# A change to a kernel

A Trainium2 kernel in raw Bass for eight cores. Each change is traced through the code before it is run; then its result is given, and at the end why.

## The inputs

From the reference program:

~~~python
kernel_name = 'mk_sandwich_d1_jaxref_1024_862c37'
def setup_inputs(seed: int = 0):
    np.random.seed(seed)
    _w = jnp.asarray
    def _L0_attn_setup():
        import jax, jax.numpy as jnp
        import numpy as np
        B, T = (4, 4096)
        D_MODEL, N_HEADS = (1024, 16)
        N_SINKS, WINDOW = (4, 512)
        D_HEAD = D_MODEL // N_HEADS
        key = jax.random.key(seed)
        k1, k2, k3, k4, k5 = jax.random.split(key, 5)
        s = D_MODEL ** (-0.5)
        x = jax.random.normal(k1, (B, T, D_MODEL), dtype=jnp.float32)
        Wq = jax.random.normal(k2, (D_MODEL, D_MODEL), dtype=jnp.float32) * s
        Wk = jax.random.normal(k3, (D_MODEL, D_MODEL), dtype=jnp.float32) * s
        Wv = jax.random.normal(k4, (D_MODEL, D_MODEL), dtype=jnp.float32) * s
        Wo = jax.random.normal(k5, (D_MODEL, D_MODEL), dtype=jnp.float32) * s
        return {'x': x, 'Wq': Wq, 'Wk': Wk, 'Wv': Wv, 'Wo': Wo}
    _L0_attn_in = _L0_attn_setup()
    def _L0_ffn_setup():
        import jax, jax.numpy as jnp
        import numpy as np
        def _bitlinear(x, w_latent):
            scale = jax.lax.stop_gradient(jnp.clip(jnp.mean(jnp.abs(w_latent), axis=1, keepdims=True), 1e-05, None))
            tern = jnp.clip(jnp.round(w_latent / scale), -1.0, 1.0)
            w = w_latent + jax.lax.stop_gradient(tern - w_latent)
            return x @ (w * scale).T
        key = jax.random.key(seed)
        ks = jax.random.split(key, 6)
        dim, hidden, rank = (1024, 4096, 16)
        B, S = (4, 4096)
        x = jax.random.normal(ks[0], (B, S, dim), dtype=jnp.float32)
        w_fc = 0.02 * jax.random.normal(ks[1], (hidden, dim), dtype=jnp.float32)
        w_proj = 0.02 * jax.random.normal(ks[2], (dim, hidden), dtype=jnp.float32)
        u = 0.02 * jax.random.normal(ks[3], (hidden, rank), dtype=jnp.float32)
        v = 0.02 * jax.random.normal(ks[4], (rank, dim), dtype=jnp.float32)
        fast_b = jax.random.normal(ks[5], (rank, rank), dtype=jnp.float32)
        gate = jnp.float32(0.05)
        return {'x': x, 'fast_b': fast_b, 'w_fc': w_fc, 'w_proj': w_proj, 'u': u, 'v': v, 'gate': gate}
    _L0_ffn_in = _L0_ffn_setup()
    _d = {
        "L0_attn_x": _L0_attn_in["x"],
        "L0_attn_Wq": _L0_attn_in["Wq"],
        "L0_attn_Wk": _L0_attn_in["Wk"],
        "L0_attn_Wv": _L0_attn_in["Wv"],
        "L0_attn_Wo": _L0_attn_in["Wo"],
        "L0_ffn_fast_b": _L0_ffn_in["fast_b"],
        "L0_ffn_w_fc": _L0_ffn_in["w_fc"],
        "L0_ffn_w_proj": _L0_ffn_in["w_proj"],
        "L0_ffn_u": _L0_ffn_in["u"],
        "L0_ffn_v": _L0_ffn_in["v"],
        "L0_ffn_gate": _L0_ffn_in["gate"],
    }
    _x0 = _d["L0_attn_x"]
    _d["L0_attn_x"] = jax.random.normal(jax.random.fold_in(jax.random.key(seed), 1), (2, 16384, 1024), dtype=_x0.dtype)
    del _x0
    return _d
~~~

## The kernel

This version passes the check below. Parts that the changes do not touch are left out, as marked.

~~~python
import numpy as np
from contextlib import ExitStack
import concourse.bass as bass
import concourse.mybir as mybir
from concourse.bass_utils import run_bass_kernel_spmd
F32 = mybir.dt.float32
BF16 = mybir.dt.bfloat16
FP8 = mybir.dt.float8e4
AF = mybir.ActivationFunctionType
ALU = mybir.AluOpType
AX = mybir.AxisListType
B, T, D = 2, 16384, 1024
HF, R = 4096, 16
NH, DH, SINKS, WIN, CTX = 16, 64, 4, 512, 516
# ... lines 15 to 19 left out
TOK = NIN + NACT
EPS = 1e-5
NEG = -1.0e9
TT = 512
NTILE = TOK // TT
NSUB = TT // 128
NI = TOK // 128
ROWB = TOK - 256
DCN = D // 128
HCN = HF // 128
OCN = D // 128
NFU = HF // 128
NPU = OCN * 4
# ... lines 33 to 53 stand in the diff
    t_x = DI("x", [TOK, D])
    t_ctx = DI("ctx", [CN, D])
# ... lines 56 to 71 left out
    with ExitStack() as octx:
        sbuf = lambda n, s, dt: octx.enter_context(nc.sbuf_tensor(n, s, dt))
        s_fc = sbuf("Sfc", [128, DCN * HF], BF16)
        s_pj = sbuf("Spj", [128, HCN * D], FP8)
        hsc2 = sbuf("hsc2", [128, NFU], F32)
        oscb = sbuf("oscb", [128, D], F32)
        cvec = sbuf("cvecs", [128, 8], F32)
        identb = sbuf("identb", [128, 128], BF16)
        identf = sbuf("identf", [128, 128], F32)
        r2 = sbuf("r2", [128, HCN * TT], BF16)
        xnT = sbuf("xnT", [128, DCN * TT], BF16)
        xs = [sbuf(f"xs{i}", [128, D], F32) for i in range(2)]
        xn = [sbuf(f"xn{i}", [128, D], BF16) for i in range(2)]
        rpp = [sbuf(f"rpp{i}", [128, TT], F32) for i in range(2)]
# ... lines 86 to 93 left out
        wsum = sbuf("wsum", [128, NUNIT], F32)
        thr = sbuf("thr", [128, NFU + OCN], F32)
# ... lines 96 to 114 stand in the diff
            wsl = [asb(f"wsl{i}", [128, DCN * 256], BF16) for i in range(2)]
            QA = asb("QA", [128, 256], BF16)
# ... lines 117 to 136 left out
            with ExitStack() as kctx:
                ksb = lambda n, s, dt: kctx.enter_context(
                    nc.sbuf_tensor(n, s, dt))
# ... lines 140 to 145 left out
        fcb = [octx.enter_context(nc.psum_tensor(f"fcb{i}", [128, 512], F32))
               for i in range(3)]
        pjp = octx.enter_context(nc.psum_tensor("pjp", [128, 1024], F32))
        xp = octx.enter_context(nc.psum_tensor("xp", [128, 1024], F32))
# ... lines 150 to 157 stand in the diff
        us3 = v3(us, R)
        xnT3 = v3(xnT, TT)
        eps_p = cvec[:, 3:4]
# ... lines 161 to 166 stand in the diff
        OT3 = OT[:, 0:DCN * NACT].rearrange("p (c t) -> p c t", t=NACT)
# ... lines 168 to 182 stand in the diff
        d_tr = [sem(f"d_tr{i}") for i in range(3)]
        d_xs = [sem("d_xs0"), sem("d_xs1")]
        d_xt = [sem("d_xt0"), sem("d_xt1")]
        d_xr = [sem("d_xr0"), sem("d_xr1")]
# ... lines 187 to 197 left out
        a_abs = sem("a_abs")
# ... lines 199 to 201 left out
        a_ut = sem("a_ut")
# ... lines 203 to 211 stand in the diff
        v_lst = sem("v_lst")
# ... lines 213 to 223 left out
        v_mx = sem("v_mx")
# ... lines 225 to 235 left out
        p_fc = sem("p_fc")
        a_rl = sem("a_rl")
        v_r2 = sem("v_r2")
        a_r2 = sem("a_r2")
        p_pj = sem("p_pj")
        v_x1 = sem("v_x1")
        a_x1 = sem("a_x1")
        v_xn = sem("v_xn")
        p_xt = sem("p_xt")
        a_xt = sem("a_xt")
        v_y = sem("v_y")
# ... lines 247 to 251 left out
        a_own = sem("a_own")
# ... lines 253 to 273 stand in the diff
                if i == NI - 1:
                    sync.dma_start(dst[:], t_xa[0:128, :]).then_inc(landed,
                                                                    16)
                    return
# ... lines 278 to 297 stand in the diff
                sync.wait_ge(v_out, i + 1)
                sync.dma_start(t_out[i * 128:(i + 1) * 128, :], yy[i % 2][:]
                               ).then_inc(d_out[i % 2], 16)
                if i + 2 < NI:
# ... lines 302 to 309 stand in the diff
                    else:
                        sync.wait_ge(v_pad, 1)
                    sync.dma_start_transpose(
                        PT[:].rearrange("p (c t) -> p c t", t=128), Pb[:]
                    ).then_inc(d_pt, 16)
# ... lines 315 to 319 left out
            sync.dma_start(x0[0], t_x[256:384, :]).then_inc(d_x0[0], 16)
            wload(3)
            sync.dma_start(us[:], t_u[:, :]).then_inc(d_us, 16)
            sync.dma_start(x0[1], t_x[384:512, :]).then_inc(d_x0[1], 16)
            for n in range(4, 7):
                wload(n)
            sync.dma_start(identf[:], t_id[:, :]).then_inc(d_idf, 16)
# ... lines 327 to 354 stand in the diff
                        after_norm2(i + s)
# ... lines 356 to 359 left out
        def _(gp):
            def rows(g):
                if g > 0:
                    gp.wait_ge(v_lnr, g)
# ... lines 364 to 366 left out
            def weights(m, src):
# ... lines 368 to 374 stand in the diff
            rows(1)
# ... lines 376 to 380 left out
            for q in range(4):
                gp.wait_ge(p_k, 2 * q + 2)
                weights(3 * q + 2, piece(t_wv, q))
                gp.wait_ge(p_q, q + 1)
                weights(3 * q + 3, piece(t_wk, q + 1) if q < 3 else
                        piece(t_wo, 0))
                gp.wait_ge(p_v, 2 * q + 2)
# ... lines 388 to 397 left out
            gp.dma_start(t_xa[0:128, :], yA).then_inc(d_xaw, 16)
            gp.wait_ge(v_att, 2)
            gp.dma_start(t_xa[128:129, :], yB[:]).then_inc(d_xaw, 16)
        @block.tensor
        def _(te):
            def turn(i):
                te.wait_ge(v_xn, i + 1)
                if i > 0:
                    te.wait_ge(a_xt, i)
                if i == 2:
                    te.wait_ge(a_ut, 1)
                for dc in range(DCN):
                    tr = te.transpose(pt[:, dc * 128:dc * 128 + 128],
# ... lines 411 to 429 stand in the diff
                mm.then_inc(p_fc, 1)
            def proj_part(i, half, lo, hi, dst):
                j, s = divmod(i, NSUB)
                for hc in range(lo, hi):
                    if s == 0 and half == 0 and j == 0:
                        te.wait_ge(a_r2, hc + 1)
                    elif s == 0 and half == 0:
# ... lines 437 to 445 stand in the diff
                n = 2 * i + half
# ... lines 447 to 452 stand in the diff
                proj_part(i, half, 0, HCN, pjb[half]).then_inc(p_pj, 1)
            def ut(g):
                te.wait_ge(v_us, g + 1)
                te.wait_ge(a_xt, NSUB if g > 0 else 2)
# ... lines 457 to 463 left out
            def low_rank(n):
# ... lines 465 to 467 left out
                for half in range(2):
                    if n > 0:
                        te.wait_ge(v_lr, 2 * (n - 1) + half + 1)
# ... lines 471 to 485 stand in the diff
                    te.wait_ge(a_rl, HCN)
                if q == 4:
                    te.wait_ge(a_osc, 1)
                te.wait_ge(v_thr, NFU // GRP + q + 1)
# ... lines 490 to 547 left out
            def values(q, k):
                w = wt(3 * q + 2)
                te.wait_ge(a_e, 4 * q + 1)
                for kk in range(2):
                    lo = (2 * k + kk) * 128
                    for dc in range(DCN):
                        mm = te.matmul(
                            xh[1 - k][:, kk * 256:kk * 256 + 256],
                            ctxT3[:, dc, lo:lo + 128],
                            w[:, dc * 256:dc * 256 + 256],
                            start=(dc == 0), stop=(dc == DCN - 1))
                if k == 1:
                    te.wait_ge(a_v, 2 * q + 1)
                    for dc in range(DCN):
                        mm = te.matmul(
                            xh[1][0:SINKS, 0:256], ctxT3[:, dc, CS:CN],
                            w[:, dc * 256:dc * 256 + 256],
                            start=(dc == 0), stop=(dc == DCN - 1))
                mm.then_inc(p_v, 1)
            def scores(h):
# ... lines 568 to 570 left out
                if k > 0:
# ... lines 572 to 578 stand in the diff
                                        (k // 2) * WIN + WIN],
# ... lines 580 to 583 left out
            def weighted(h):
# ... lines 585 to 590 stand in the diff
                    te.matmul(xh[1][r, 128:256],
# ... lines 592 to 597 left out
            def row_scores():
                te.wait_ge(a_e, NH)
                for c in range(DCN):
                    mm = te.matmul(xh[0][0:NH, 0:SINKS],
# ... lines 602 to 617 left out
            def outputs(p):
# ... lines 619 to 628 left out
                for c in range(DCN):
                    mm = te.matmul(xh[1][0:1, cols], OT3[:, c, 128:129],
                                   w[:, c * 256:c * 256 + 256],
                                   start=(c == 0), stop=(c == DCN - 1))
                mm.then_inc(p_wo, 1)
            def attend(t):
                if 1 <= t <= NG:
                    ln_turn(t - 1)
                elif T_QUAD <= t < T_LAST:
                    q, s = divmod(t - T_QUAD, QSTEPS)
                    if s < 2:
                        keys(q, s)
                    elif s == 2:
                        queries(q)
                    elif s in (5, 6):
                        values(q, s - 5)
                    elif s in STEP_S:
                        scores(4 * q + STEP_S[s])
                    elif s in STEP_O:
                        weighted(4 * q + STEP_O[s])
# ... lines 649 to 659 left out
            for half in range(2):
                mm = te.matmul(pjb[half][0:16, :], fbTg[:],
                               vsb[:, half * 512:half * 512 + 512],
                               start=True, stop=True)
            mm.then_inc(p_g, 1)
# ... lines 665 to 670 left out
            turn(3)
# ... lines 672 to 681 stand in the diff
                    ut(n // GRP + 1)
                if n + 3 < NFU:
                    low_rank(n + 3)
                if n > NFU and n % GRP == 3:
                    out_scale((n - NFU) // 4)
# ... lines 687 to 703 stand in the diff
                            attend(fc_step(j, hc))
# ... lines 705 to 713 stand in the diff
            def settled(inst):
# ... lines 715 to 721 left out
            def rstd1(i):
                sc.wait_ge(v_x1, i + 1)
                rstd(rs1[:, i:i + 1], lv1[:, i:i + 1],
                     mv1[:, 2 * i + 1:2 * i + 2]).then_inc(a_x1, 1)
            def rstd2(i):
                sc.wait_ge(v_y2, i + 1)
                rstd(rs2[:, i:i + 1], lv2[:, i:i + 1],
                     mv2[:, 2 * i + 1:2 * i + 2]).then_inc(a_y2, 1)
            def turned(i):
                s = i % NSUB
                sc.wait_ge(p_xt, i + 1)
                sc.activation(xnT3[:, :, s * 128:s * 128 + 128],
                              pt[:].rearrange("p (c t) -> p c t", t=128),
                              AF.Copy).then_inc(a_xt, 1)
            def relu(j, hc):
                n = HCN * j + hc
                if 1 < n < HCN + 2:
                    sc.wait_ge(a_r2, n - 1)
# ... lines 740 to 746 stand in the diff
                sc.wait_ge(a_rl, hc + 1)
# ... lines 748 to 766 stand in the diff
            def ut_copy(g):
                if g > 1:
                    sc.wait_ge(p_lr, 2 * GRP * (g - 1))
                sc.wait_ge(p_ut, g + 1)
                sc.activation(uTs[0:16, (g % 2) * 512:(g % 2) * 512 + 512],
                              pt[0:16, 0:512], AF.Copy).then_inc(a_ut, 1)
# ... lines 773 to 805 left out
            def values(q, k):
                sc.wait_ge(p_v, 2 * q + k + 1)
                cp = sc.activation(Vt[:, k * 512:k * 512 + 512], xh[1 - k],
                                   AF.Copy)
                if k == 1:
                    cp = sc.activation(VS[:, q * 256:q * 256 + 256],
                                       xh[1][0:SINKS, 0:256], AF.Copy)
                cp.then_inc(a_v, 1)
# ... lines 814 to 842 left out
            def outputs(p):
                if p % 2 == 1:
                    cols = slice((p // 2) * 512, (p // 2) * 512 + 512)
                    sc.wait_ge(p_wo, p + 1)
                    sc.activation(yA[:, cols], xh[0], AF.Copy)
# ... lines 848 to 853 stand in the diff
                    if t > 0:
                        ln_turned(t - 1)
                elif t < T_LAST:
                    q, s = divmod(t - T_QUAD, QSTEPS)
                    if s < 2:
                        keys(q, s)
                    elif s == 2:
                        queries(q)
                    elif s in (5, 6):
                        values(q, s - 5)
                    elif s in STEP_S:
                        scores(4 * q + STEP_S[s])
                    elif s in STEP_O:
                        weighted(4 * q + STEP_O[s])
# ... lines 868 to 905 left out
            abssum(5)
# ... lines 907 to 916 stand in the diff
                    out_scale(0)
                if 3 <= n < HCN + 3:
                    relu(0, n - 3)
                    square(n - 3)
# ... lines 921 to 930 stand in the diff
                            rstd2(i - 1)
                        if hc % 4 == 3:
                            attend(fc_step(j, hc))
                for s in range(NSUB):
                    if more and s < 3:
# ... lines 936 to 946 stand in the diff
            own = [0]
            def settled(inst):
                own[0] += 1
# ... lines 950 to 961 stand in the diff
                ve.bn_stats(st6[:, 0:6], rows1(i)[:, 0:512])
                settled(ve.bn_stats(st6[:, 6:12], rows1(i)[:, 512:1024]))
                ve.bn_aggr(mv1[:, 2 * i:2 * i + 2], st6[:]).then_inc(v_x1, 1)
            def apply1(i):
# ... lines 966 to 974 stand in the diff
                stats1(i)
                apply1(i)
            def scaled(i, half):
                n = 2 * i + half
                cols = slice(512 * half, 512 * half + 512)
                if half == 0 and i > 1:
                    ve.wait_ge(d_out[i % 2], 16 * (i // 2))
                if i < NSUB and half == 0:
                    src = held[i]
                    ve.wait_ge(p_early, i + 1)
                else:
                    src = pjb[i % 2] if i < NSUB else pjb[half]
                    ve.wait_ge(p_pj, n + 1)
                ve.tensor_tensor(yy[i % 2][:, cols], src, oscb[:, cols],
                                 ALU.mult).then_inc(v_y, 1)
                ve.wait_ge(v_y, n + 1)
                if half == 0 and i > 0:
                    ve.wait_ge(v_y2, i)
                ve.bn_stats(s2[:, 6 * half:6 * half + 6],
                            yy[i % 2][:, cols]).then_inc(v_st, 1)
            def stats2(i):
                ve.wait_ge(v_st, 2 * i + 2)
                ve.bn_aggr(mv2[:, 2 * i:2 * i + 2], s2[:]).then_inc(v_y2, 1)
            def norm2(i):
                ve.wait_ge(a_y2, i + 1)
                settled(ve.tensor_scalar(yy[i % 2][:], yy[i % 2][:],
                                         mv2[:, 2 * i:2 * i + 1],
                                         rs2[:, i:i + 1],
                                         ALU.subtract, ALU.mult))
            def plus_x(i):
                ve.wait_ge(d_xr[i % 2], 16 * (i // 2 + 1)
                           + (16 if i == NI - 2 else 0))
                ve.tensor_tensor(yy[i % 2][:], yy[i % 2][:], xr[i % 2][:],
                                 ALU.add).then_inc(v_out, 1)
# ... lines 1009 to 1017 stand in the diff
                if g < NFU // GRP:
# ... lines 1019 to 1022 left out
                    ve.tensor_tensor(hsc2[:, c], thr[:, c], thr[:, c],
                                     ALU.mult).then_inc(v_thr, 1)
# ... lines 1025 to 1027 left out
                    ve.tensor_tensor(
# ... lines 1029 to 1032 left out
                        ALU.mult).then_inc(v_us, 1)
                else:
# ... lines 1035 to 1040 left out
                    ve.tensor_scalar(nthr[:, q:q + 1], thr[:, q:q + 1], -1.0,
                                     None, ALU.mult).then_inc(v_thr, 1)
                ve.wait_ge(v_thr, g + 1)
            def cut(n):
                g = n // GRP
# ... lines 1046 to 1054 stand in the diff
                if n < NFU:
                    for half in range(2):
# ... lines 1057 to 1075 stand in the diff
                settled(ve.bn_stats(ast6[0:n, 6:12], src[:, 512:1024]))
                ve.bn_aggr(amv[0:n, 2 * g:2 * g + 2],
# ... lines 1078 to 1108 left out
            def row_scores():
# ... lines 1110 to 1115 left out
                ve.tensor_scalar(nmx[0:NH, 1:2], nmx[0:NH, 0:1], 0.125, None,
                                 ALU.mult).then_inc(v_mx, 1)
                ve.wait_ge(a_e, NH + 1)
                settled(ve.reciprocal(nmx[0:NH, 3:4], nmx[0:NH, 2:3]))
                ve.tensor_scalar(pB[:], sB[:, 4:8], nmx[0:NH, 3:4], None,
                                 ALU.mult).then_inc(v_pn, 1)
            def residual(k, y, x):
# ... lines 1123 to 1126 left out
                settled(ve.tensor_scalar(y, y, amv[0:n, 2 * g:2 * g + 1],
                                         ars[0:n, g:g + 1], ALU.subtract,
                                         ALU.mult))
# ... lines 1130 to 1136 stand in the diff
                    if s in STEP_S:
                        scores(4 * q + STEP_S[s])
                elif t == T_LAST:
                    row_scores()
                elif t == T_NORM:
                    residual(0, yA, xA)
                elif t == T_NORM + 1:
                    residual(1, yB[:], xB)
# ... lines 1145 to 1154 left out
            cut(1)
# ... lines 1156 to 1169 stand in the diff
                            scaled(i - 1, 1)
# ... lines 1171 to 1178 left out
                for s in range(NSUB):
                    if j == 0 and s == 0:
                        ve.wait_ge(a_osc, 2)
                        scaled(0, 0)
                    if more and s < 3:
                        norm1(i + 4 + s)
                        if s == 2:
# ... lines 1186 to 1197 stand in the diff
            scaled(NI - 1, 1)
# ... lines 1199 to 1202 left out
def _stage_inputs(L0_attn_x, Wq, Wk, Wv, Wo, fast_b, w_fc, w_proj, u, v, gate):
# ... lines 1204 to 1209 left out
    shared = {
        "wq": _stw(Wq),
        "wk": _stw(Wk),
# ... lines 1213 to 1219 stand in the diff
        "fbT": np.ascontiguousarray(np.asarray(fast_b, np.float32).T),
        "gate": np.full((R, 1), np.asarray(gate, np.float32), np.float32),
        "cvec": np.tile(np.array([[1.0, 0.5, -0.5, EPS, 2.0, -1.0, 0, 0]],
# ... lines 1223 to 1264 left out
~~~

## The check

Each version is built for the chip and then run in the instruction-level simulator with its race detector on. The run must end, and the outputs must be finite and agree with the reference within bounds. A version can fail by a data race, a semaphore race, a deadlock, NaN or inf, wrong values, a read of memory that it has not written, or a refusal by the build. The simulator fills memory that was never written with NaN and refuses most reads of bytes that still belong to an earlier tile.

## Change 1, to the kernel above

~~~diff
--- before.py
+++ after.py
@@ -33,21 +33,36 @@
 NUNIT = NFU + NPU
 GRP = 4
 NSLOT = 9
-AHEAD = 8
+NRING9 = 49
+SLOT = [n % NSLOT if n < NRING9 else (7, 8, 0, 1, 2, 3)[(n - NRING9) % 6]
+        for n in range(NUNIT)]
+TURN_OF = [SLOT[:n].count(SLOT[n]) for n in range(NUNIT)]
+USERS = [[n for n in range(NUNIT) if SLOT[n] == k] for k in range(NSLOT)]
+AFTER = {n: m for u in USERS for n, m in zip(u, u[1:])}
+XROWS = {11: 0, 13: 1, 15: 2, 17: 3}
+XTURN = 36
+SUMS = [[u for u in range(8, NUNIT)
+         if u - (8 if u < NRING9 else 5) == n] for n in range(NUNIT)]
+CHUNKS = [[] for n in range(NUNIT)]
+for c in range(24):
+    CHUNKS[36 + 3 * c // 4 if c < 16 else 48 + 3 * (c - 16) // 2].append(c)
+LATE = range(24, HCN)
+STATS = {25: 4, 26: 5, 27: 6, 28: 7}
 NG = 6
 GROWS = [128, 128, 128, 128, 128, 5]
 CA, CB, CS, CN = 512, 640, 641, 645
 T_QUAD = NG + 1
-QSTEPS = 17
+QSTEPS = 13
 T_LAST = T_QUAD + 4 * QSTEPS
 T_WO = T_LAST + 3
 T_NORM = T_WO + 4
-STEP_S = {3: 0, 8: 1, 11: 2, 14: 3}
-STEP_O = {7: 0, 10: 1, 13: 2, 16: 3}
+STEP_S = {3: 0, 6: 1, 8: 2, 10: 3}
+STEP_D = {4: 0, 7: 1, 9: 2, 11: 3}
+STEP_O = {7: 0, 9: 1, 11: 2, 12: 3}
 def fc_step(j, hc):
-    return 4 + 16 * (j - 1) + hc // 4
+    return 16 * (j - 2) + hc // 4 - 1
 def proj_step(j, s, half):
-    return s if j == 0 else 4 + 16 * (j - 1) + 8 + 2 * s + half
+    return 16 * (j - 2) + 7 + 2 * s + half
 def build_nc():
     nc = bass.Bass("TRN2", target_bir_lowering=False)
     DI = lambda n, s: nc.dram_tensor(n, s, F32, kind="ExternalInput")
@@ -96,19 +111,23 @@
         nthr = sbuf("nthr", [128, NFU + OCN], F32)
         rthr = sbuf("rthr", [128, NFU], F32)
         xy = [sbuf(f"xy{i}", [128, D], F32) for i in range(4)]
+        with ExitStack() as rctx:
+            r2b = rctx.enter_context(
+                nc.sbuf_tensor("r2b", [128, HCN * TT], BF16))
         with ExitStack() as pctx:
             psb = lambda n, s, dt: pctx.enter_context(nc.sbuf_tensor(n, s, dt))
-            stg = xy + [psb(f"stg{i}", [128, D], F32) for i in range(3)] + xs
-            below = [psb(f"below{i}", [128, D], BF16) for i in range(2)]
-            tern = [psb(f"tern{i}", [128, D], BF16) for i in range(3)]
-            absd = psb("absd", [128, D], BF16)
+            us = psb("us", [128, NFU * R], F32)
+            uTs = psb("uTs", [16, 2 * GRP * 128], BF16)
+            gfold = psb("gfold", [16, D], BF16)
             usd = psb("usd", [128, 2 * GRP * R], BF16)
-            uTs = psb("uTs", [16, 2 * GRP * 128], BF16)
-            us = psb("us", [128, NFU * R], F32)
-            gfold = psb("gfold", [16, D], BF16)
             fbTf = psb("fbTf", [16, R], F32)
             fbTg = psb("fbTg", [16, R], F32)
             gatef = psb("gatef", [16, 1], F32)
+            tern = [psb(f"tern{i}", [128, D], BF16) for i in range(3)]
+            stg = xy + [psb(f"stg{i}", [128, D], F32) for i in range(3)] + xs
+            below = [psb(f"below{i}", [128, D], BF16) for i in range(2)]
+            absd = psb("absd", [128, D], FP8)
+            tern8 = [psb(f"ternp{i}", [128, D], FP8) for i in range(3)]
         with ExitStack() as actx:
             asb = lambda n, s, dt: actx.enter_context(nc.sbuf_tensor(n, s, dt))
             ctxT = asb("ctxT", [128, DCN * CN + 2], BF16)
@@ -150,8 +169,8 @@
         pt = octx.enter_context(nc.psum_tensor("pt", [128, 1024], BF16))
         pjb = [pjp[:, 0:512], pjp[:, 512:1024]]
         xh = [xp[:, 0:512], xp[:, 512:1024]]
+        late = [pjb[0], pjb[1], pt[:].bitcast(F32)]
         held = [xh[0], xh[1], fcb[0][:], fcb[1][:]]
-        tbank = [b.bitcast(BF16) for b in pjb]
         xb = [b.bitcast(BF16) for b in xh]
         v3 = lambda t, w: t[:].rearrange("p (c t) -> p c t", t=w)
         sfc3 = v3(s_fc, HF)
@@ -161,6 +180,10 @@
         vsb = r2[0:16, 4 * D:6 * D].bitcast(F32)
         x0 = [r2[:, 2 * D * k:2 * D * k + 2 * D].bitcast(F32)
               for k in range(2)]
+        xe = [s_pj[:, 4 * D * k:4 * D * k + 4 * D].bitcast(F32)
+              for k in range(NSUB)]
+        xne = [oscb[:, k * D // 2:(k + 1) * D // 2].bitcast(BF16)
+               for k in range(2)]
         xr = xy[0:2]
         yy = xy[2:4]
         ctxT3 = ctxT[:, 0:DCN * CN].rearrange("p (c t) -> p c t", t=CN)
@@ -168,15 +191,18 @@
         yA = ctxT[:, 0:2 * D].bitcast(F32)
         xA = ctxT[:, 2 * D:4 * D].bitcast(F32)
         xB = wsl[0][0:1, :].bitcast(F32)
-        def spj_cols(n):
-            q, k = divmod(n - NFU, 4)
-            return s_pj[:].rearrange("p (c o) -> p c o", o=D)[
-                :, 8 * k:8 * k + 8, q * 128:q * 128 + 128]
+        spj_pair = s_pj[:].bitcast(BF16).rearrange("p (c o) -> p c o", o=D)
+        spj_even = s_pj[:].rearrange("p (c o e) -> p c e o", o=D, e=2)
+        def squares(j):
+            return r2b if j == 1 else r2
+        def xn_of(i):
+            return xne[i - 6] if i in (6, 7) else xn[i % 2][:]
         sem = lambda n: octx.enter_context(nc.semaphore(n))
         d_cst = sem("d_cst")
         d_cv = sem("d_cv")
         d_w = sem("d_w")
         d_us = sem("d_us")
+        d_xe = [sem(f"d_xe{i}") for i in range(NSUB)]
         d_idf = sem("d_idf")
         d_x0 = [sem("d_x00"), sem("d_x01")]
         d_stg = [sem(f"d_stg{i}") for i in range(NSLOT)]
@@ -203,9 +229,7 @@
         v_ab = sem("v_ab")
         p_lr = sem("p_lr")
         v_lr = sem("v_lr")
-        p_un = sem("p_un")
         p_early = sem("p_early")
-        a_ev = sem("a_ev")
         p_osc = sem("p_osc")
         a_osc = sem("a_osc")
         v_zero = sem("v_zero")
@@ -253,21 +277,25 @@
         block = octx.enter_context(nc.Block())
         @block.sync
         def _(sync):
+            def turned(m):
+                if m < NFU:
+                    sync.dma_start_transpose(
+                        sfc3[:, :, m * 128:m * 128 + 128], tern[m % 3][:]
+                    ).then_inc(d_tr[m % 3], 16)
+                else:
+                    q, k = divmod(m - NFU, 4)
+                    sync.dma_start_transpose(
+                        spj_pair[:, 4 * k:4 * k + 4, q * 128:q * 128 + 128],
+                        tern8[m % 3][:].bitcast(BF16)
+                    ).then_inc(d_tr[m % 3], 16)
             def wload(n):
-                m = n - NSLOT
-                if m >= 0:
-                    sync.wait_ge(v_ab, m + 1)
-                    if m < NFU:
-                        sync.dma_start_transpose(
-                            sfc3[:, :, m * 128:m * 128 + 128], tern[m % 3][:]
-                        ).then_inc(d_tr[m % 3], 16)
                 if n < NFU:
                     src = t_wfc[n * 128:(n + 1) * 128, :]
                 else:
                     q, k = divmod(n - NFU, 4)
                     src = t_wpj[q * 128:(q + 1) * 128, k * D:(k + 1) * D]
-                sync.dma_start(stg[n % NSLOT][:], src).then_inc(
-                    d_stg[n % NSLOT], 16)
+                sync.dma_start(stg[SLOT[n]][:], src).then_inc(
+                    d_stg[SLOT[n]], 16)
             def load(dst, i, landed):
                 if i >= NI - 2:
                     sync.wait_ge(d_xaw, 32)
@@ -278,20 +306,22 @@
                 sync.dma_start(dst[:], t_x[i * 128:(i + 1) * 128, :]
                                ).then_inc(landed, 16)
                 if i == NI - 2:
-                    sync.wait_ge(landed, 16 * (i // 2 + (landed is not
-                                                         d_xs[0])))
+                    sync.wait_ge(landed, 16 * (i // 2 - 2 if landed is d_xs[0]
+                                               else i // 2 + 1))
                     sync.dma_start(dst[0:1, :], t_xa[128:129, :]
                                    ).then_inc(landed, 16)
+            def turn(i):
+                s = i % NSUB
+                sync.dma_start_transpose(
+                    xnT3[:, :, s * 128:s * 128 + 128], xn_of(i)
+                ).then_inc(d_xt[i % 2], 16)
             def after_norm1(i):
                 if i >= NI:
                     return
                 sync.wait_ge(v_xn, i + 1)
                 if i % NSUB == 0:
                     sync.wait_ge(p_fc, HCN * (i // NSUB))
-                s = i % NSUB
-                sync.dma_start_transpose(
-                    xnT3[:, :, s * 128:s * 128 + 128], xn[i % 2][:]
-                ).then_inc(d_xt[i % 2], 16)
+                turn(i)
                 if i + 2 < NI:
                     load(xs[i % 2], i + 2, d_xs[i % 2])
             def after_norm2(i):
@@ -302,8 +332,8 @@
                     load(xr[i % 2], i + 2, d_xr[i % 2])
             def attend(t):
                 q, s = divmod(t - T_QUAD, QSTEPS)
-                if 0 <= q < 4 and s in STEP_S:
-                    h = 4 * q + STEP_S[s]
+                if 0 <= q < 4 and s in STEP_D:
+                    h = 4 * q + STEP_D[s]
                     sync.wait_ge(v_pn, h + 1)
                     if h > 0:
                         sync.wait_ge(p_o, h)
@@ -327,28 +357,44 @@
             sync.wait_ge(v_xn, 1)
             wload(7)
             sync.wait_ge(v_xn, 2)
-            for n in range(8, NUNIT):
-                wload(n)
-            sync.wait_ge(v_ab, NUNIT - 2)
-            load(xs[0], 4, d_xs[0])
-            sync.wait_ge(v_ab, NUNIT - 1)
-            load(xs[1], 5, d_xs[1])
-            sync.wait_ge(v_ab, NUNIT)
-            load(xr[0], 0, d_xr[0])
-            load(xr[1], 1, d_xr[1])
+            wload(8)
+            for m in range(NUNIT):
+                sync.wait_ge(v_ab, m + 1)
+                turned(m)
+                if m in AFTER:
+                    wload(AFTER[m])
+                if m in XROWS:
+                    k = XROWS[m]
+                    sync.dma_start(xe[k], t_x[512 + 128 * k:640 + 128 * k, :]
+                                   ).then_inc(d_xe[k], 16)
+                if m == XTURN:
+                    sync.wait_ge(v_xn, 2 * NSUB)
+                    sync.wait_ge(p_fc, HCN)
+                    for k in range(NSUB):
+                        turn(NSUB + k)
+                if m == USERS[7][-1]:
+                    load(xs[0], 8, d_xs[0])
+                if m == USERS[8][-1]:
+                    load(xs[1], 9, d_xs[1])
+                if m == USERS[1][-1]:
+                    load(xr[1], 1, d_xr[1])
+                if m == USERS[0][-1]:
+                    load(xr[0], 0, d_xr[0])
             for j in range(NTILE):
                 i = NSUB * j
+                if j > 1:
+                    attend(fc_step(j, 3))
                 if j > 0:
-                    attend(fc_step(j, 3))
                     after_norm2(i - 1)
+                if j > 1:
                     for hc in range(7, HCN, 4):
                         attend(fc_step(j, hc))
                 for s in range(NSUB):
-                    if s < 3:
+                    if j > 0 and s < 3:
                         after_norm1(i + 4 + s)
                         if s == 2:
                             after_norm1(i + 7)
-                    if j > 0:
+                    if j > 1:
                         attend(proj_step(j, s, 0))
                         attend(proj_step(j, s, 1))
                     if s < 3:
@@ -368,7 +414,7 @@
                 gp.dma_start(wsl[m % 2][:], src).then_inc(d_wt[m % 2], 16)
             piece = lambda t, q: t[q * 128:(q + 1) * 128, :]
             gp.dma_start(identb[:], t_id[:, :]).then_inc(d_cst, 16)
-            gp.wait_ge(p_un, NPU)
+            gp.wait_ge(p_pj, 4 * NSUB)
             rows(0)
             gp.dma_start(mask[:], t_mw[:, :]).then_inc(d_msk, 16)
             gp.dma_start(msB[:], t_ms[:, :]).then_inc(d_msk, 16)
@@ -411,19 +457,23 @@
                                       xn[i % 2][:, dc * 128:dc * 128 + 128],
                                       identb[:])
                 tr.then_inc(p_xt, 1)
+            def rows_in(j):
+                te.wait_ge(d_xt[0], 32 * j)
+                te.wait_ge(d_xt[1], 32 * j)
             def fc(j, hc):
                 n = HCN * j + hc
-                if 2 < n < HCN + 3:
-                    te.wait_ge(a_rl, n - 2)
-                elif n > 2:
+                if j == 0:
+                    if n > 2:
+                        te.wait_ge(a_rl, n - 2)
+                    te.wait_ge(d_tr[hc % 3], 16 * (hc // 3 + 1))
+                elif n - 3 >= HCN:
                     te.wait_ge(v_r2, n - 2 - HCN)
-                if j == 0:
-                    te.wait_ge(d_tr[hc % 3], 16 * (hc // 3 + 1))
-                if j == 1 and hc < 3:
-                    te.wait_ge((a_osc, v_y, v_y)[hc], (2, 5, 7)[hc])
+                if j == 2 and hc < 3:
+                    te.wait_ge((v_y, a_osc, v_y)[hc], (7, 2, 5)[hc])
+                bank = late[hc % 3] if j == 1 else fcb[n % 3][:, 0:TT]
                 for dci in range(DCN):
                     mm = te.matmul(
-                        fcb[n % 3][:, 0:TT],
+                        bank,
                         s_fc[:, dci * HF + hc * 128:dci * HF + hc * 128 + 128],
                         xnT[:, dci * TT:(dci + 1) * TT],
                         start=(dci == 0), stop=(dci == DCN - 1))
@@ -437,9 +487,10 @@
                         te.wait_ge(v_r2, HCN * (j - 1) + hc + 1)
                     mm = te.matmul(
                         dst,
-                        r2[:, hc * TT + s * 128:hc * TT + s * 128 + 128],
-                        s_pj[:, hc * D + half * 512:
-                             hc * D + half * 512 + 512],
+                        squares(j)[:, hc * TT + s * 128:
+                                   hc * TT + s * 128 + 128],
+                        spj_even[:, hc // 2, hc % 2,
+                                 half * 512:half * 512 + 512],
                         start=(hc == 0), stop=(hc == HCN - 1))
                 return mm
             def proj(i, half):
@@ -447,6 +498,8 @@
                 if i < NSUB:
                     if i > 1:
                         te.wait_ge(v_y, n - 3)
+                    else:
+                        te.wait_ge(v_r2, HCN)
                     proj_part(i, 1, 0, HCN, pjb[i % 2]).then_inc(p_pj, 2)
                     return
                 te.wait_ge(v_y, n - 1)
@@ -471,15 +524,9 @@
                     te.matmul(xh[half], uTs[0:16, c:c + 128],
                               gfold[0:16, half * 512:half * 512 + 512],
                               start=True, stop=True).then_inc(p_lr, 1)
-            def unit(n):
-                if n > NFU + 1:
-                    te.wait_ge(a_ev, n - NFU - 1)
-                te.wait_ge(v_ab, n + 1)
-                for blk in range(DCN):
-                    cols = slice(blk * 128, blk * 128 + 128)
-                    mm = te.transpose(tbank[n % 2][:, cols],
-                                      tern[n % 3][:, cols], identb[:])
-                mm.then_inc(p_un, 1)
+            def weights_in(n):
+                for m in range(n - 3, n):
+                    te.wait_ge(d_tr[m % 3], 16 * (m // 3 + 1))
             def out_scale(q):
                 if q == 0:
                     te.wait_ge(d_idf, 16)
@@ -572,7 +619,7 @@
                     te.wait_ge(a_e, h)
                 if k == 1:
                     te.wait_ge(a_v, 2 * q + 2)
-                if k == 2:
+                if k == 3:
                     te.wait_ge(a_o, 2 * q + 1)
                 qa = QA[r, (k // 2) * 128:(k // 2) * 128 + 128]
                 te.matmul(xh[0], qa, KT[r, (k // 2) * WIN:
@@ -585,6 +632,8 @@
                 q, k = divmod(h, 4)
                 r = slice(64 * (h % 2), 64 * (h % 2) + 64)
                 te.wait_ge(d_pt, 16 * (h + 1))
+                if k < 3:
+                    te.wait_ge(v_mx, h + 2)
                 if k == 0:
                     te.wait_ge(a_v, 2 * q + 2)
                 for kc in range(4):
@@ -672,10 +721,12 @@
             low_rank(1)
             te.wait_ge(a_xt, NSUB)
             for n in range(NUNIT):
-                if n >= NFU:
-                    unit(n)
                 if 2 <= n < HCN + 2:
                     fc(0, n - 2)
+                for hc in CHUNKS[n]:
+                    if hc == 0:
+                        rows_in(1)
+                    fc(1, hc)
                 if n == 0:
                     low_rank(2)
                 if n == 1 or (n > 1 and n % GRP == 0 and n + 4 < NFU):
@@ -687,17 +738,18 @@
                 if n >= NFU + 16:
                     m = n - NFU - 16
                     if m == 0:
-                        te.wait_ge(a_ev, 16)
+                        weights_in(NFU + 16)
                     mm = proj_part(m // 4, 0, m % 4 * 8, m % 4 * 8 + 8,
                                    held[m // 4])
                     if m % 4 == 3:
                         mm.then_inc(p_early, 1)
-            te.wait_ge(a_ev, NPU)
+            for hc in LATE:
+                fc(1, hc)
+            weights_in(NUNIT)
             for j in range(NTILE):
                 i = NSUB * j
-                if j > 0:
-                    te.wait_ge(d_xt[0], 32 * j)
-                    te.wait_ge(d_xt[1], 32 * j)
+                if j > 1:
+                    rows_in(j)
                     for hc in range(HCN):
                         fc(j, hc)
                         if hc % 4 == 3:
@@ -705,9 +757,11 @@
                 for s in range(NSUB):
                     if j > 0:
                         proj(i + s, 0)
+                    if j > 1:
                         attend(proj_step(j, s, 0))
                     proj(i + s, 1)
-                    attend(proj_step(j, s, 1))
+                    if j > 1:
+                        attend(proj_step(j, s, 1))
         @block.scalar
         def _(sc):
             own = [0]
@@ -740,7 +794,8 @@
                 elif n > 1:
                     sc.wait_ge(v_r2, n - 1 - HCN)
                 sc.wait_ge(p_fc, n + 1)
-                sc.activation(rpp[n % 2][:], fcb[n % 3][:, 0:TT], AF.Relu,
+                bank = late[hc % 3] if j == 1 else fcb[n % 3][:, 0:TT]
+                sc.activation(rpp[n % 2][:], bank, AF.Relu,
                               scale=(hsc2 if j > 0 else thr)[:, hc:hc + 1]
                               ).then_inc(a_rl, 1)
             def square(hc):
@@ -748,19 +803,17 @@
                 sc.activation(r2[:, hc * TT:(hc + 1) * TT], rpp[hc % 2][:],
                               AF.Square).then_inc(a_r2, 1)
             def abssum(n):
-                sc.wait_ge(d_stg[n % NSLOT], 16 * (n // NSLOT + 1))
+                sc.wait_ge(d_stg[SLOT[n]], 16 * (TURN_OF[n] + 1))
                 if n > 0:
                     sc.wait_ge(a_abs, n)
-                sc.activation(absd[:], stg[n % NSLOT][:], AF.Abs,
-                              accum_out=wsum[:, n:n + 1]).then_inc(a_abs, 1)
-            def evac(n):
-                sc.wait_ge(p_un, n - NFU + 1)
-                sc.activation(spj_cols(n),
-                              tbank[n % 2].rearrange("p (c t) -> p c t",
-                                                     t=128),
-                              AF.Copy, saturate=False).then_inc(a_ev, 1)
+                sc.activation(absd[:], stg[SLOT[n]][:], AF.Abs,
+                              accum_out=wsum[:, n:n + 1],
+                              saturate=False).then_inc(a_abs, 1)
             def out_scale(half):
                 sc.wait_ge(p_osc, 4 * half + 4)
+                if half == 0:
+                    sc.wait_ge(d_xt[0], 32)
+                    sc.wait_ge(d_xt[1], 32)
                 sc.activation(oscb[:, half * 512:half * 512 + 512],
                               fcb[2][:, 0:512], AF.Copy,
                               scale=8.0).then_inc(a_osc, 1)
@@ -848,6 +901,8 @@
                     sc.activation(yB[:, cols], xh[1][0:1, :],
                                   AF.Copy).then_inc(a_wo, 1)
             def attend(t):
+                if t < 0:
+                    return
                 if t <= NG:
                     if t < NG:
                         norm_rstd(t, GROWS[t])
@@ -907,10 +962,12 @@
             abssum(6)
             abssum(7)
             for n in range(NUNIT):
-                if n + AHEAD < NUNIT:
-                    abssum(n + AHEAD)
-                if n >= NFU:
-                    evac(n)
+                for hc in CHUNKS[n - 1] if n > 0 else ():
+                    relu(1, hc)
+                if n in STATS:
+                    rstd1(STATS[n])
+                for u in SUMS[n]:
+                    abssum(u)
                 if n == 1:
                     ut_copy(1)
                 if n == NFU + 15:
@@ -921,10 +978,14 @@
                 if n > 1 and n % GRP == 0 and n + 4 < NFU:
                     ut_copy(n // GRP + 1)
             out_scale(1)
+            for hc in LATE:
+                relu(1, hc)
             for j in range(NTILE):
                 i = NSUB * j
-                more = j + 1 < NTILE
-                if j > 0:
+                more = 0 < j < NTILE - 1
+                if j == 1:
+                    rstd2(i - 1)
+                if j > 1:
                     for hc in range(HCN):
                         relu(j, hc)
                         if hc == 3:
@@ -936,11 +997,12 @@
                         rstd1(i + 4 + s)
                         if s == 2:
                             rstd1(i + 7)
-                    if j > 0:
+                    if j > 1:
                         attend(proj_step(j, s, 0))
                     if s < 3:
                         rstd2(i + s)
-                    attend(proj_step(j, s, 1))
+                    if j > 1:
+                        attend(proj_step(j, s, 1))
             rstd2(NI - 1)
         @block.vector
         def _(ve):
@@ -950,12 +1012,16 @@
                 inst.then_inc(v_own, 1)
                 ve.wait_ge(v_own, own[0])
             def rows1(i):
-                return x0[i - 2] if i in (2, 3) else xs[i % 2][:]
+                if i in (2, 3):
+                    return x0[i - 2]
+                return xe[i - 4] if 4 <= i < 8 else xs[i % 2][:]
             def stats1(i):
                 if i in (2, 3):
                     ve.wait_ge(d_x0[i - 2], 16)
+                elif 4 <= i < 8:
+                    ve.wait_ge(d_xe[i - 4], 16)
                 else:
-                    ve.wait_ge(d_xs[i % 2], 16 * (i // 2 + (i < 2))
+                    ve.wait_ge(d_xs[i % 2], 16 * (1 if i < 2 else i // 2 - 2)
                                + (16 if i == NI - 2 else 0))
                 if i > 0:
                     ve.wait_ge(v_x1, i)
@@ -966,9 +1032,9 @@
                 ve.wait_ge(a_x1, i + 1)
                 if 1 < i < 6:
                     ve.wait_ge(p_xt, i - 1)
-                elif i > 1:
+                elif i > 7:
                     ve.wait_ge(d_xt[i % 2], 16 * (i // 2 - 2))
-                ve.tensor_scalar(xn[i % 2][:], rows1(i),
+                ve.tensor_scalar(xn_of(i), rows1(i),
                                  mv1[:, 2 * i:2 * i + 1], rs1[:, i:i + 1],
                                  ALU.subtract, ALU.mult).then_inc(v_xn, 1)
             def norm1(i):
@@ -1009,9 +1075,13 @@
             def square(j, hc):
                 n = HCN * j + hc
                 ve.wait_ge(a_rl, n + 1)
-                ve.tensor_tensor(r2[:, hc * TT:(hc + 1) * TT],
-                                 fcb[n % 3][:, 0:TT], rpp[n % 2][:],
-                                 ALU.mult).then_inc(v_r2, 1)
+                if j == 1 and hc in (0, LATE[0]):
+                    m = NFU if hc == 0 else NUNIT
+                    for k in range(m - 3, m):
+                        ve.wait_ge(d_tr[k % 3], 16 * (k // 3 + 1))
+                bank = late[hc % 3] if j == 1 else fcb[n % 3][:, 0:TT]
+                ve.tensor_tensor(squares(j)[:, hc * TT:(hc + 1) * TT], bank,
+                                 rpp[n % 2][:], ALU.mult).then_inc(v_r2, 1)
             def group(g):
                 ve.wait_ge(a_abs, GRP * g + GRP)
                 c = slice(GRP * g, GRP * g + GRP)
@@ -1046,9 +1116,7 @@
                 if n % GRP == 0 and n >= NFU:
                     group(g)
                 c = n if n < NFU else NFU + g - NFU // GRP
-                if n >= NFU + 3:
-                    ve.wait_ge(p_un, n - NFU - 2)
-                elif n > 2:
+                if n > 2:
                     ve.wait_ge(d_tr[n % 3], 16 * (n // 3))
                 if n > 1:
                     ve.wait_ge(v_ab, n - 1)
@@ -1057,19 +1125,21 @@
                         cols = slice(half * 512, half * 512 + 512)
                         ve.wait_ge(p_lr, 2 * n + half + 1)
                         ve.scalar_tensor_tensor(
-                            below[n % 2][:, cols], stg[n % NSLOT][:, cols],
+                            below[n % 2][:, cols], stg[SLOT[n]][:, cols],
                             nthr[:, c:c + 1], xh[half], ALU.is_lt,
                             ALU.subtract).then_inc(v_lr, 1)
                     ve.wait_ge(v_lr, 2 * n + 2)
                 else:
                     settled(ve.tensor_scalar(below[n % 2][:],
-                                             stg[n % NSLOT][:],
+                                             stg[SLOT[n]][:],
                                              nthr[:, c:c + 1], None,
                                              ALU.is_lt))
-                ve.scalar_tensor_tensor(tern[n % 3][:], stg[n % NSLOT][:],
+                dst, sat = ((tern[n % 3][:], None) if n < NFU else
+                            (tern8[n % 3][:], False))
+                ve.scalar_tensor_tensor(dst, stg[SLOT[n]][:],
                                         thr[:, c:c + 1], below[n % 2][:],
-                                        ALU.is_gt,
-                                        ALU.subtract).then_inc(v_ab, 1)
+                                        ALU.is_gt, ALU.subtract,
+                                        saturate=sat).then_inc(v_ab, 1)
             def stats(g, src):
                 n = src.shape[0]
                 ve.bn_stats(ast6[0:n, 0:6], src[:, 0:512])
@@ -1130,7 +1200,7 @@
                 ve.wait_ge(d_act, 16 * (k + 1))
                 ve.tensor_tensor(y, y, x, ALU.add).then_inc(v_att, 1)
             def attend(t):
-                if t < NG:
+                if 0 <= t < NG:
                     ln(t)
                 elif T_QUAD <= t < T_LAST:
                     q, s = divmod(t - T_QUAD, QSTEPS)
@@ -1156,14 +1226,27 @@
             for n in range(NUNIT):
                 if n > 1 and n % GRP == 0 and n + 4 < NFU:
                     group(n // GRP + 1)
+                for hc in CHUNKS[n - 1] if n > 0 else ():
+                    square(1, hc)
                 if n + 2 < NUNIT:
                     cut(n + 2)
                 if n == 0:
                     group(1)
+                if n + 1 in STATS:
+                    stats1(STATS[n + 1])
+                if n in STATS:
+                    apply1(STATS[n])
+            for hc in LATE:
+                square(1, hc)
             for j in range(NTILE):
                 i = NSUB * j
-                more = j + 1 < NTILE
-                if j > 0:
+                more = 0 < j < NTILE - 1
+                if j == 1:
+                    scaled(i - 1, 1)
+                    stats2(i - 1)
+                    norm2(i - 1)
+                    plus_x(i - 1)
+                if j > 1:
                     for hc in range(HCN):
                         square(j, hc)
                         if hc == 1:
@@ -1186,12 +1269,13 @@
                             norm1(i + 7)
                     if j > 0 or s > 0:
                         scaled(i + s, 0)
-                    if j > 0:
+                    if j > 1:
                         attend(proj_step(j, s, 0))
                     if s < 3:
                         scaled(i + s, 1)
                         stats2(i + s)
-                    attend(proj_step(j, s, 1))
+                    if j > 1:
+                        attend(proj_step(j, s, 1))
                     if s < 3:
                         norm2(i + s)
                         plus_x(i + s)
@@ -1213,7 +1297,8 @@
         "wv": _stw(Wv),
         "wo": _stw(Wo),
         "wfc": np.ascontiguousarray(np.asarray(w_fc, np.float32)),
-        "wpj": np.ascontiguousarray(np.asarray(w_proj, np.float32)),
+        "wpj": np.ascontiguousarray(np.asarray(w_proj, np.float32).reshape(
+            D, HCN // 2, 2, 128).transpose(0, 1, 3, 2).reshape(D, HF)),
         "u": np.ascontiguousarray(np.asarray(u, np.float32).reshape(
             NFU, 128, R).transpose(1, 0, 2).reshape(128, NFU * R)),
         "v": np.ascontiguousarray(np.asarray(v, np.float32)),
~~~

### Trace

**Step 1. Hunks in order.**
- Constants: `SLOT`, `TURN_OF`, `USERS`, `AFTER`, `SUMS`, `CHUNKS`, `LATE`, `STATS`. `QSTEPS` goes 17 to 13; `STEP_S`, `STEP_O` and new `STEP_D` are re-timed; `fc_step` and `proj_step` now start at j=2.
- SBUF: `r2b` (32 KiB) overlays the preparation buffers; `absd` becomes FP8; `tern8` is added.
- Views: `late` (pjb, pt), `xe` inside `s_pj`, `xne` inside `oscb`, `spj_pair`, `spj_even`.
- Semaphores: `d_xe` added; `p_un` and `a_ev` removed.
- Sync: `turned(m)`, new wload order, `XROWS`, `XTURN`, loads of rows 8 and 9, `attend` on `STEP_D`.
- GpSimd: start gate `p_pj >= 16`.
- Tensor: tile 1 fc interleaved into the units, `squares(j)`, `weights_in`, new waits in `scores` and `weighted`.
- Scalar and vector: tile 1 relu and square in the unit loop, `evac` gone, early norms 4..7, attend only for j>1.
- Host: `wpj` columns are permuted.

**Step 2. Space.** Printed permanent buffers: 65536 + 32768 + 32768 + 8192 + 4096 + 8192 + 4096 + 4096 + 16384 = 176128, and small ones 128+32+256+512+256+160+160+128 = 1632. The preparation set is 2048+2048+2048+256+64+64+4+6144+12288+4096+1024+3072 = 33156. Sum: 210916. The usable limit per partition is about 212,800, leaving about 1,900 bytes over this sum for left-out lines 86 to 93, padding aside. Those lines are not shown, so no refusal can be read from this.

**Step 3. Ring.** Units 45..48 use slots 0..3, 49 uses 7, 50 uses 8, 51 uses 0, 54 uses 3, 55 uses 7, 63 uses 0. Does any reload come early? `wload(AFTER[m])` follows `v_ab >= m+1`, so the cut has read the slot, and its group had waited `a_abs`. `abssum(51)` runs at scalar n=46, as `cut(48)` at vector n=46 needs; its load needs only v_ab of 45. No cycle here.

**Step 4. r2b over live buffers.** Chunk hc covers bytes 1024·hc onward. Slots 4, 5 and 6 end with units 40, 41 and 42; hc 12, 16 and 20 are squared at vector n=46, 49 and 55. `tern` is protected by the hc=0 wait on `d_tr` for 29..31. Chunk 23 ends at 24576, before `below` at about 24.9 KB. Chunk 24 waits for transposes 61..63, and group 15 waited for the last `absd` write. The overlay is ordered.

**Step 5. Do the d_tr counts mix?** `cut(32)` waits `d_tr[2] >= 160`, so transpose 29 has landed before 32 is issued. The same holds at 48 (`d_tr[0] >= 256`). One transpose is in flight per `d_tr` semaphore, and all transposes come from one queue, so two transposing streams are never in flight together, which the Trainium skill's "DMA: Bandwidth & Descriptors" warns against.

**Step 6. Early rows.** `xe` occupies 16384 bytes of `s_pj`. Its last reader is `apply1(7)` at vector n=28; `turned(32)` first writes there after `cut(32)` at n=30. `xne` is in `oscb`; `out_scale(0)` waits both `d_xt >= 32`. Row 8 waits `d_xs[0] >= 32`, its second load. These agree.

**Step 7. Projection layout.** The host places original column (2c+e)·128+p at 256c+2p+e. The 2-byte transpose puts the pair at partition p, chunk c. `spj_even[:, hc//2, hc%2, ...]` reads hidden chunk hc. Row absolute sums do not depend on the permutation. Values match.

**Step 8. PSUM.** fc(1,hc) uses pjb[0], pjb[1], pt; hc=3 waits `v_r2 >= 1`. For tile 2, n=64 uses fcb[1] and waits v_y 7 (held[3]), 65 uses fcb[2] and waits a_osc 2, 66 uses fcb[0] and waits v_y 5 (held[2]). `proj(0)` and `proj(1)` wait `v_r2 >= 32` before taking pjb. Each reuse has its reader's wait.

**Step 9. Attention start.** p_pj gains 4·2 in tile 0 and 8·1 in tile 1, so 16 means r2b has been read. fc_step(2,3) = -1, a no-op; fc_step(2,31)=6; proj_step(2,0,0)=7; proj_step(2,3,1)=14; fc_step(3,3)=15. The steps are contiguous.

**Step 10. Does each new step reach its function?** Quad 0 starts at t=7. The tensor dispatch is unchanged:
`if s < 2: keys`, `elif s == 2: queries`, `elif s in (5, 6): values(q, s - 5)`, `elif s in STEP_S: scores(...)`, `elif s in STEP_O: weighted(...)`.
By hand with `STEP_S = {3: 0, 6: 1, 8: 2, 10: 3}`: s=0,1 keys; s=2 queries; s=3 scores(0); s=4 nothing; s=5 values(0,0); s=6 values(0,1), and the chain ends there. Entry 6:1 is never reached, so scores(1) is never issued on the tensor engine. The old table had 8:1, which did not meet (5, 6). The scalar `attend` has the same chain, so scalar scores(1) is skipped too. The vector side tests `if s in STEP_S` after left-out or diffed lines, and does enter scores(1) at s=6.

**Step 11. Can anything make up for it?** At s=7 (t=14, tile 2, last projection step) the tensor engine runs weighted(0), k=0, with the new `te.wait_ge(v_mx, h + 2)`, which is v_mx >= 2. Vector scores(1) would supply that count; its body is left out, but it must consume a score matrix nobody produces. Even if that wait were met, s=8 gives scores(2) with `te.wait_ge(a_e, h)`, a_e >= 2. Scalar has run scores(0) only, since head 1 fell to `values`, and its next scores call is head 2, which needs the tensor engine's scores(2). That is a closed circle. Sync also waits `v_pn >= 2` at s=7 for head 1's transpose. No printed line restores the missing head.

**Step 12. Later steps.** s=9, 11 and 12 reach weighted(1..3), and s=10 reaches scores(3), without collision. With 13 steps, T_NORM+1 = 67 falls at fc_step(6,19), before the d_xaw wait of row NI-2 if NTILE is 8 (its definition is partly left out). That wait would be fine if head 1 existed.

**Step 13. Weighing.** The preparation overlay, ring, layout and PSUM hand-overs close on printed waits. The certain fault is the collision of s=6 with `values`: head 1 of the first quad is dropped on two engines while others wait for its counts. The forecast is a hang in tile 2, around t=13 to 15. A space refusal or an unseen race stays possible but has less support.

Verdict before the run: it deadlocks (chance of passing: 4 in 100).

### Result

The version deadlocked.

~~~text
DeadlockException: Deadlock detected!
simulate(): machine quiescent with 5 timeline(s) still parked — deadlock:
  Core 0: PE waits for DVE, DVE waits for PE.
  Core 0: PE is stuck at I-2773 (EventSemaphore, just before kernel.py:640): v_mx (Sem166) is 1 and must be >= 2. DVE I-8819 (TensorScalarPtr, kernel.py:1170) would add 1, but comes 5 instructions after I-8814, where DVE is stuck; 15 more instructions would add to it.
  Core 0: DVE is stuck at I-8814 (EventSemaphore, just before kernel.py:1166): p_s (Sem165) is 1 and must be >= 2. PE I-2821 (Matmult, kernel.py:628) would add 1, but comes 48 instructions after I-2773, where PE is stuck; 11 more instructions would add to it.
  Core 0: PL is stuck at I-513 (EventSemaphore, just before kernel.py:414): p_k (Sem159) is 2 and must be >= 4. PE I-3036 (Matmult, kernel.py:567) would add 1, but comes 263 instructions after I-2773, where PE is stuck; 5 more instructions would add to it.
  Core 0: SP is stuck at I-322 (EventSemaphore, just before kernel.py:342): v_pn (Sem168) is 1 and must be >= 2. DVE I-8823 (TensorScalarPtr, kernel.py:1177) would add 1, but comes 9 instructions after I-8814, where DVE is stuck; 15 more instructions would add to it.
  Core 0: ACT is stuck at I-7002 (EventSemaphore, just before kernel.py:798): p_fc (Sem178) is 96 and must be >= 97. PE I-2790 (Matmult, kernel.py:475) would add 1, but comes 17 instructions after I-2773, where PE is stuck; 159 more instructions would add to it.
~~~

## Trying a fix

Step 10 found it. PE holds at v_mx 1 of 2 in weighted(0), DVE at p_s 1 of 2 in scores(1). `scores` with k == 1 waits for both `values`, so these must move to s = 4 and 5, on PE and ACT alike.

~~~diff
--- before.py
+++ after.py
@@ -690,6 +690,6 @@
                     elif s == 2:
                         queries(q)
-                    elif s in (5, 6):
-                        values(q, s - 5)
+                    elif s in (4, 5):
+                        values(q, s - 4)
                     elif s in STEP_S:
                         scores(4 * q + STEP_S[s])
@@ -915,6 +915,6 @@
                     elif s == 2:
                         queries(q)
-                    elif s in (5, 6):
-                        values(q, s - 5)
+                    elif s in (4, 5):
+                        values(q, s - 4)
                     elif s in STEP_S:
                         scores(4 * q + STEP_S[s])
~~~

All 13 steps now carry one call each on PE, and scores(1) at s = 6 follows both values, whose a_v it waits for. Its p_s releases DVE, whose v_mx releases weighted(0) at s = 7. The sync waits of STEP_D look only to the same or earlier steps. No buffer or count changes. The risk is a second fault behind the first, in the overlapped scores and weighted parts with left-out lines, or in the last rows. Chance of passing: 83 in 100.

The patched version passed the check.

The pass confirms the values at s = 4 and 5 on both engines and shows no second fault in the simulator; the patched version was not run on a chip. The patch cures the fault, since head 1's scores are issued again, and gives up no part of the change. "these must move" is too strong: `STEP_S`, `STEP_D` and `STEP_O` could be re-timed around (5, 6), with more steps. "No buffer or count changes" holds for the wait thresholds only: the increments of `p_s` grow.

## Why change 1 failed

The rule that decides the case is the order of the `elif` tests in the code: `elif s in (5, 6):` stands before `elif s in STEP_S:` and takes any step that both name. Before the change the table put head 1 at step 8, which (5, 6) does not meet. A chip would be harmed too, since the semaphore waits can never be met.

The trace in hindsight. The step that decided it is 10, which ran s=0 to 6 through the chain by hand; step 11 then named the wait of `weighted(0)` and that of SP, and both stand in the message. It also named t=14, the last projection step of tile 2. The message gives no step number, but its `p_fc` of 96, three full tiles of fc, fits that. Step 13 speaks of head 1 of the first quad only as the case met first. The `p_s` counts show that every quad loses one: 1 done, 1, and 11 more make 13, which is 12 heads and likely one for the row scores. Steps 2, 11 and 12 lean on left-out lines (small buffers, the body of the vector `scores`, `NTILE`). The result settles that the build accepted the space. The pass of the patched version supports steps 3 to 9 in the simulator.

To carry over. When a step table is re-timed and shares an if/elif chain with fixed step numbers, run every step value through the chain on each engine and check that every table entry is still reached.
